# A change to a kernel

A Trainium2 kernel in raw Bass. Each change is traced through the code before it is run; then its result is given, and at the end why.

## The inputs

The reference program's inputs, by name, type and shape:

~~~text
x: float32 [100000, 48]
src: int32 [25000]
dst: int32 [25000]
edge_attr_40: float32 [25000, 40]
edge_weight: float32 [25000]
node_type_119: int32 [100000]
node_vec: float32 [100000]
L0_gnn_W1: float32 [48, 40]
L0_gnn_b1: float32 [48]
L0_gnn_W2: float32 [48, 48]
L0_gnn_b2: float32 [48]
L0_gnn_emb: float32 [119, 32]
L0_gnn_adaptW: float32 [32, 32]
L0_gnn_gamma: float32 [48]
L0_gnn_beta: float32 [48]
~~~

## The kernel

This version passes the check below. Parts that the changes do not touch are left out, as marked.

~~~python
from contextlib import ExitStack
import concourse.bass as bass
from concourse import mybir
ALU = mybir.AluOpType
ACT = mybir.ActivationFunctionType
BF16 = mybir.dt.bfloat16
F32 = mybir.dt.float32
I32 = mybir.dt.int32
AX_X = mybir.AxisListType.X
P = 128
N = 100000
H = 48
E = 25000
R_ATTR = 40
NZ = 119
G = 32
CUTOFF = 6.0
EPS = 1e-5
TOT_MIN = 1e-8
C = 4
EC = C * P
A = 2
B = C // A
NCH = -(-E // EC)
EPAD = NCH * EC
NT = NCH * C
RING = 4
PEEL = RING + 1
TG = 10
AHEAD = 13
TAIL = 4
ARING = 3
PACE = 3
BLOCKS = C * (C + 1) // 2
W = H + 2
S = H + 2
TRASH = N
LOADS = 10
PAD_ROW = N + 2 * P
SUM_J = 784
SUM_ROWS = P * SUM_J
CLEAR_J = 56
CLEARS = SUM_J // CLEAR_J
assert SUM_ROWS > PAD_ROW and SUM_J % CLEAR_J == 0
ZK = 4
ZR = ZK * P
ZW = -(-N // ZR)
NJ = N // P
REST = N - NJ * P
XJ = NJ + 1
CJ = 17
CA = 10
XP = 9
TRING = 4
NST = XJ // CJ
TPEEL = 10
assert (NST - TPEEL) % 12 == 0
ARENA = 14744
BK = 65
assert NST * CJ == XJ
XLOOP = (NCH - PEEL) * CJ
CLEAR_ROW = 700
SETUP_ROW = 680
FREE_PIECE = SETUP_ROW // CJ
SET_PHASE = 10
SET_VTS = 44
SET_TOTAL = 50
TRAIL = 9
FIRST = 13
OC = 12
OC_END = (8, 0)
GA = 9
ZRING = 3
UNROLL = 12
SPLIT = ((0, CA), (CA, CJ))
LAST = 6
def gnn_resnorm(nc, x, table, src_row, dst_col, src_col, weight, attr, z_rows, z_before, w1, b1, w2, emb_t, adapt_t,
                gamma, beta, out):
    sums = nc.dram_tensor("sums", (SUM_ROWS, S), F32, kind="Internal").ap()
    ctx = ExitStack()
    with ctx:
        def sb(name, shape, dt):
            return ctx.enter_context(nc.sbuf_tensor(name, shape, dt))
        def sem(name):
            return ctx.enter_context(nc.semaphore(name))
        def bank(name):
            return ctx.enter_context(nc.psum_tensor(name, [P, 512], F32))
        xc = sb("xc", [P, XJ, H], F32)
        late = xc[:, :, :].rearrange("p j k -> p (j k)")
        clear = late[:, CLEAR_ROW * H:CLEAR_ROW * H + CLEAR_J * S]
        assert CLEAR_ROW * H + CLEAR_J * S <= NJ * H
        def early(n, at, dt=F32, parts=P):
            a = late[0:parts, SETUP_ROW * H + at:SETUP_ROW * H + at + n]
            assert SETUP_ROW * H + at + n <= CLEAR_ROW * H
            return a if dt == F32 else a.bitcast(dt)
        srci = early(NT, 0, I32)
        embs, vts = early(NZ, NT, parts=G), early(NZ, NT + NZ, parts=G)
# ... lines 98 to 101 left out
        def carve(n, dt=F32, parts=P):
            size = n if dt != BF16 else -(-n // 2)
            at[0] += size
            assert at[0] <= ARENA
            a = arena[0:parts, at[0] - size:at[0]]
            return (a if dt == F32 else a.bitcast(dt))[:, 0:n]
        def carve3(j, k, dt=F32, parts=P):
            return carve(j * k, dt, parts).rearrange("p (j k) -> p j k", k=k)
        row = [carve(EC, I32) for _ in range(RING)]
# ... lines 111 to 153 left out
        xg_at = at[0]
        xg = carve3(XJ, 1)
        at[0] = 0
        agg_all = carve3(TRING * CJ, S)
        agg_t = [agg_all[:, q * CJ:(q + 1) * CJ, :] for q in range(TRING)]
        y_t = [carve3(CJ, H) for _ in range(TRING)]
        z_t = [carve3(CJ, H) for _ in range(TRING)]
        sq = carve3(2 * CJ, H)
        vsum = [carve3(CJ, 1) for _ in range(TRING)]
        assert at[0] <= xg_at
        gam = sb("gam", [P, 1, H], F32)
        bet = sb("bet", [P, 1, H], F32)
        bsum = sb("bsum", [P, 1, 1], F32)
        eps = sb("eps", [P, 1], F32)
        spare = sb("spare", [P, 1], F32)
        identf = sb("identf", [P, P], F32)
        mean_w = sb("mean_w", [P, P], F32)
        ones = sb("ones", [BK, P], BF16)
        bet_k = sb("bet_k", [BK, 1, H], BF16)
        ss = sb("ss", [P, 2 * CJ, 1], F32)
        sd = sb("sd", [P, 2 * CJ, 1], F32)
        rs = [sb(f"rs{n}", [P, 2 * CJ, 1], F32) for n in range(2)]
        bet_part = sb("bet_part", [P, 1, H], BF16)
        ps = [ctx.enter_context(nc.psum_tensor(f"ps{n}", [P, 2, 512], F32)) for n in range(4)]
        p_type, p_hid = ps[0][:, 0, :], ps[0][:, 1, :]
        p_gate, p_pair = ps[1][:, 0, :], ps[1][:, 1, :]
        p_agg = ps[2][:, 0, :]
        p_gx = ps[2][:, 1, 0:XP * H].rearrange("p (j k) -> p j k", k=H)
        p_xs = ps[2][:, 1, XP * H:XP * H + CJ].rearrange("p (j k) -> p j k", k=1)
        p_ms = ps[2][:, 1, XP * H + CJ:XP * H + CJ + C].rearrange("p (j k) -> p j k", k=1)
        p_gc = ps[2][:, 1, 512 - H:512].rearrange("p (j k) -> p j k", k=H)
        assert XP * H + CJ + C <= 512 - H
        p_look = [ps[3][:, n, :] for n in range(2)]
        p_z = ps
        p_gam = ps[ZRING][:, 0, 64:64 + H].rearrange("p (j k) -> p j k", j=1)
        p_rm = ps[ZRING][:, 0, 128:128 + 2 * CJ].rearrange("p (j k) -> p j k", k=1)
        p_vr = ps[ZRING][:, 1, 64:64 + 2 * CJ].rearrange("p (j k) -> p j k", k=1)
        p_vx = [ps[ZRING][:, 1, 128 + 64 * n:128 + 64 * n + 2 * CJ].rearrange("p (j k) -> p j k", k=1) for n in range(2)]
        p_rt = [ps[ZRING][:, n, 0:2 * CJ].rearrange("p (j k) -> p j k", k=1) for n in range(2)]
        s_w = sem("s_w")
        s_x = sem("s_x")
        s_xp = [sem(f"s_xp{r}") for r in range(RING)]
        s_clear = sem("s_clear")
        s_zero = sem("s_zero")
# ... lines 198 to 201 left out
        s_sc = sem("s_sc")
# ... lines 203 to 227 left out
        s_moved = sem("s_moved")
        s_idx = sem("s_idx")
        s_m1 = sem("s_m1")
        s_m2 = sem("s_m2")
        s_msg = sem("s_msg")
        s_ag = sem("s_ag")
        s_ev = sem("s_ev")
        s_xs = sem("s_xs")
        s_xd = sem("s_xd")
        s_gx = sem("s_gx")
        s_xg = sem("s_xg")
        s_gm = sem("s_gm")
        s_mv = sem("s_mv")
        s_agg = [sem(f"s_agg{q}") for q in range(TRING)]
        s_out = [sem(f"s_out{q}") for q in range(TRING)]
        s_rm, s_rt, s_t, s_y, s_q1, s_q2, s_ss, s_sd, s_rs, s_u, s_v, s_vs, s_z, s_o, s_op = (
            sem(n) for n in ("s_rm", "s_rt", "s_t", "s_y", "s_q1", "s_q2", "s_ss", "s_sd", "s_rs", "s_u", "s_v", "s_vs",
                             "s_z", "s_o", "s_op"))
        s_gam, s_vd = sem("s_gam"), sem("s_vd")
        s_vr, s_vx = sem("s_vr"), sem("s_vx")
        block = ctx.enter_context(nc.Block())
        def nth(c, first, ring, each):
            if isinstance(c, int):
                return (c // ring + 1) * each
            return (c - first % ring) * (each // ring) + each
        def row_z(q, a, b):
            n = int(a >= CA)
            return p_z[q][:, n, (a - n * CA) * H:(b - n * CA) * H].rearrange("p (j k) -> p j k", k=H)
        def outs(f):
            return OC_END[f - NST] if f >= NST - 2 else OC
        def turns(eng, body):
            for n in range(TPEEL):
                body(n, n, lambda lag, n=n: n >= lag)
            with eng.Fori(0, (NST - TPEEL) // UNROLL - 1) as i:
                for k in range(UNROLL):
                    body(i * UNROLL + (TPEEL + k), TPEEL + k, lambda lag: True)
            for n in range(NST - UNROLL, NST + LAST):
                body(n, n, lambda lag, n=n: n - lag < NST)
        @block.sync
        def _(sp):
# ... lines 268 to 270 left out
            def load(c):
                r = c % RING
                if c >= RING:
                    sp.wait_ge(s_mask, c - (RING - 1))
                    sp.wait_ge(s_ab, c - (RING - 1))
                    sp.wait_ge(s_g1, c - (RING - 1))
                sp.dma_start(row[r][:, :], src_row[c:c + 1, :].partition_broadcast(P).rearrange("p a k -> p (a k)")).then_inc(s_row[r], 16)
                sp.dma_start(att[r], attr[c:c + 1].rearrange("a r k -> (a r) k")).then_inc(s_row[r], 16)
# ... lines 279 to 283 left out
            sp.wait_ge(s_clear, 2)
            sp.wait_ge(s_w, 16 * LOADS)
            sp.wait_ge(s_src, 16)
            for n in range(2):
                sp.dma_start(sums_p[:, n * CLEAR_J * S:(n + 1) * CLEAR_J * S], clear).then_inc(s_zero, 16)
            for c in range(2, RING):
                load(c)
            for n in range(2, CLEARS):
                sp.dma_start(sums_p[:, n * CLEAR_J * S:(n + 1) * CLEAR_J * S], clear).then_inc(s_zero, 16)
            for k in range(NCH - PEEL):
                if k >= PACE:
                    sp.wait_ge(s_pool, k - PACE + 1)
                if k + RING < NCH:
                    load(k + RING)
                if k == FREE_PIECE:
                    sp.wait_ge(s_zero, 16 * CLEARS)
                    sp.wait_ge(s_set, SET_TOTAL)
                lo = k * CJ
                sp.dma_start(xc[:, lo:lo + CJ, :], x_v[:, lo:lo + CJ, :]).then_inc(s_xp[k % RING], 16)
            load(NCH - 1)
            sp.wait_ge(s_xpad, 1)
            sp.dma_start(xc[:, XLOOP:NJ, :], x_v[:, XLOOP:NJ, :]).then_inc(s_x, 16)
            sp.dma_start(xc[0:REST, NJ, :], x[NJ * P:N, :]).then_inc(s_x, 16)
            sums_v = sums[0:NJ * P, :].rearrange("(p j) c -> p j c", p=P)
            out_v = out[0:NJ * P, :].rearrange("(p j) c -> p j c", p=P)
            sp.wait_ge(s_sc, NCH * 64)
            sp.wait_ge(s_gp, NCH)
            sp.wait_ge(s_ag, NCH)
            def fetch(k, f):
                q = f % TRING
                if f >= TRING:
                    sp.wait_ge(s_t, k - (TRING - 1))
                    sp.wait_ge(s_vr, k - (TRING - 1))
                for a, b in ((0, CJ // 2), (CJ // 2, CJ)):
                    sp.dma_start(agg_t[q][:, a:b, :], sums_v[:, bass.ds(k * CJ + a, b - a), :]).then_inc(s_agg[q], 16)
            def store(k, f):
                sp.wait_ge(s_o, k + 1)
                sp.wait_ge(s_op, k + 1)
                sp.dma_start(out_v[:, bass.ds(k * CJ, CJ), :], z_t[f % TRING]).then_inc(s_out[f % TRING], 16)
            first = FIRST
            for k in range(first):
                fetch(k, k)
                if k >= TRAIL:
                    store(k - TRAIL, k - TRAIL)
            last = NST - 1
            assert (last - first) % TRING == 0
            with sp.Fori(0, (last - first) // TRING) as i:
                for k in range(TRING):
                    fetch(i * TRING + (first + k), first + k)
                    store(i * TRING + (first + k - TRAIL), first + k - TRAIL)
            q = last % TRING
            sp.wait_ge(s_t, last - (TRING - 1))
            sp.wait_ge(s_vr, last - (TRING - 1))
            sp.dma_start(agg_t[q][:, 0:CJ - 1, :], sums_v[:, last * CJ:NJ, :]).then_inc(s_agg[q], 16)
            sp.dma_start(agg_t[q][0:REST, CJ - 1, :], sums[NJ * P:N, :]).then_inc(s_agg[q], 16)
            for k in range(last - TRAIL, last):
                store(k, k)
            sp.wait_ge(s_op, NST)
            sp.dma_start(out_v[:, last * CJ:NJ, :], z_t[q][:, 0:CJ - 1, :]).then_inc(s_out[q], 16)
            sp.dma_start(out[NJ * P:N, :], z_t[q][0:REST, CJ - 1, :]).then_inc(s_out[q], 16)
            for r in range(TRING):
                sp.wait_ge(s_out[r], 16 * (1 + len(range(r, NST, TRING)) + (r == q)))
        @block.gpsimd
        def _(pool):
            nc.gpsimd.memset(ident[:, :], 0.0).then_inc(s_cst, 1)
            nc.gpsimd.memset(flip[:, :], -1.0).then_inc(s_cst, 1)
            nc.gpsimd.iota(lane[:, :], [[0, 1]], base=0, channel_multiplier=-1,
                           allow_small_or_imprecise_dtypes=True).then_inc(s_cst, 1)
            nc.gpsimd.iota(types[:, :], [[2, NZ]], base=0, channel_multiplier=0,
                           allow_small_or_imprecise_dtypes=True).then_inc(s_cst, 1)
            nc.gpsimd.iota(trash[:, :].rearrange("p (g b) -> p g b", b=2), [[0, NT // 2], [P, 2]], base=TRASH,
                           channel_multiplier=1, allow_small_or_imprecise_dtypes=True).then_inc(s_cst, 1)
            nc.gpsimd.iota(nodes[:, :], [[1, ZW]], base=0, channel_multiplier=0,
                           allow_small_or_imprecise_dtypes=True).then_inc(s_cst, 1)
            nc.gpsimd.iota(edge[:, :], [[-P * ZW, ZK]], base=0, channel_multiplier=-ZW,
                           allow_small_or_imprecise_dtypes=True).then_inc(s_cst, 1)
            pool.wait_ge(s_cst, 7)
            nc.gpsimd.affine_select(out=flip[:, :], in_=flip[:, :], compare_op=ALU.not_equal, fill=1.0,
                                    base=0, pattern=[[P, ZK]], channel_multiplier=1).then_inc(s_cst, 1)
            nc.gpsimd.affine_select(out=ident[:, :], in_=ident[:, :], compare_op=ALU.not_equal, fill=1.0,
                                    base=0, pattern=[[-1, P]], channel_multiplier=1).then_inc(s_cst, 1)
            pool.wait_ge(s_tri, 1)
            nc.gpsimd.affine_select(out=tri[:, (C - 1) * P:C * P], in_=tri[:, (C - 1) * P:C * P], compare_op=ALU.is_ge, fill=0.0,
                                    base=0, pattern=[[-1, P]], channel_multiplier=1).then_inc(s_cst, 1)
            def gather(g):
                c, t = g // C, g % C
                r = c % TG
                if g == 0:
                    pool.wait_ge(s_col, 16)
                if t == 0 and c >= TG:
                    pool.wait_ge(s_msg, c - (TG - 1))
                pool.indirect_dma_start(tg[r][:, t, :], None, table, bass.IndirectOffsetOnAxis(
                    ap=cols[:, g:g + 1], axis=0)).then_inc(s_tg[r], 16)
            def scatter(c):
                r, q = c % RING, c % ARING
                pool.wait_ge(s_ev, c + 1)
                pool.wait_ge(s_idx, c + 1)
                if c == 0:
                    pool.wait_ge(s_zero, 16 * CLEARS)
                else:
                    pool.wait_ge(s_sc, c * 16 * C)
                pool.sem_inc(s_pool, 1)
                for t in range(C):
                    pool.indirect_dma_start(sums, bass.IndirectOffsetOnAxis(ap=idx[r][:, t:t + 1], axis=0),
                                            agg[q][:, t, :], None, compute_op=ALU.add).then_inc(s_sc, 16)
            first = AHEAD * C
            for g in range(first):
                gather(g)
            spread = NCH - TAIL
            for c in range(NCH):
                scatter(c)
                if c < spread:
                    for g in range(first + (NT - first) * c // spread, first + (NT - first) * (c + 1) // spread):
                        gather(g)
            def turn_t(n, f, on):
                if on(1):
                    k, q = n - 1, (f - 1) % TRING
                    pool.wait_ge(s_t, k + 1)
                    nc.gpsimd.tensor_tensor(y_t[q], y_t[q], xc[:, bass.ds(k * CJ, CJ), :], ALU.add).then_inc(s_y, 1)
                if on(3):
                    k, q = n - 3, (f - 3) % TRING
                    pool.wait_ge(s_u, k + 1)
                    nc.gpsimd.tensor_tensor(y_t[q][:, 0:GA, :], y_t[q][:, 0:GA, :], gam[:, :, :].broadcast_to([P, GA, H]),
                                            ALU.mult).then_inc(s_v, 1)
                if on(2):
                    k, q = n - 2, (f - 2) % TRING
                    pool.wait_ge(s_rs, n - 1)
                    nc.gpsimd.tensor_tensor(y_t[q], y_t[q], rs[f % 2][:, 0:CJ, :].broadcast_to([P, CJ, H]),
                                            ALU.mult).then_inc(s_u, 1)
            turns(pool, turn_t)
        @block.scalar
        def _(act):
# ... lines 416 to 423 left out
            act.dma_start(gam[:, 0, :], gamma.partition_broadcast(P).rearrange("p a k -> p (a k)")).then_inc(s_w, 16)
            act.dma_start(bet[:, 0, :], beta.partition_broadcast(P).rearrange("p a k -> p (a k)")).then_inc(s_w, 16)
            act.wait_ge(s_set, SET_PHASE)
            nc.scalar.activation(tf[:, :], ph[:, :], ACT.Sin, scale=6.283185).then_inc(s_sin, 1)
            act.wait_ge(s_w, 16 * LOADS)
            act.wait_ge(s_set, SET_TOTAL)
            def compare(c, f, ks):
                if 0 in ks:
                    act.wait_ge(s_row[f % RING], nth(c, f, RING, 32))
                    if f >= 2:
                        act.wait_ge(s_look, 2 * (c - 1))
                for k in ks:
                    last = nc.scalar.activation(above[f % 2][:, k, :], row[f % RING], ACT.Sign, bias=edge[:, k:k + 1])
                if ZK - 1 in ks:
                    last.then_inc(s_ab, 1)
            def one_hot(c, f):
                act.wait_ge(s_bc, c + 1)
                nc.scalar.activation(apart, p_type[:, 0:EC], ACT.Abs, bias=lane).then_inc(s_apart, 1)
                act.wait_ge(s_apart, c + 1)
                if f >= 1:
                    act.wait_ge(s_aa, c)
                nc.scalar.activation(onehot, apart, ACT.Relu, scale=-1.0, bias=1.0).then_inc(s_oh, 1)
            def layer(c, f):
                act.wait_ge(s_g1, c + 1)
                if f >= 1:
                    act.wait_ge(s_g2, c)
                nc.scalar.activation(hid[0:A * H, :], p_hid[0:A * H, 0:B * P], ACT.Silu, bias=b1s).then_inc(s_si, 1)
            def gates(c, f):
                act.wait_ge(s_g2, c + 1)
                act.wait_ge(s_wb, c + 1)
                if f >= 1:
                    act.wait_ge(s_m1, c)
                for t in range(C):
                    last = nc.scalar.activation(gated[:, t, :], p_gate[:, t * H:(t + 1) * H], ACT.Identity,
                                                scale=wj_a[:, t:t + 1], bias=wb_a[:, t:t + 1])
                last.then_inc(s_gp, 1)
            def evacuate(c, f):
                act.wait_ge(s_ag, c + 1)
                if f >= ARING:
                    act.wait_ge(s_sc, (c - (ARING - 1)) * 16 * C)
                nc.scalar.activation(agg[f % ARING], p_agg[:, 0:C * S].rearrange("p (t k) -> p t k", k=S),
                                     ACT.Copy).then_inc(s_ev, 1)
            def turn(c, f, more=True):
                if more:
                    compare(c + 1, f + 1, (0, 1))
                    one_hot(c + 1, f + 1)
                    layer(c + 1, f + 1)
                    compare(c + 1, f + 1, (2,))
                gates(c, f)
                if f >= 1:
                    evacuate(c - 1, f - 1)
                if more:
                    compare(c + 1, f + 1, (3,))
# ... lines 477 to 484 left out
            def scaled(f, h, a, b):
                q = f % TRING
                for j in range(a, b):
                    last = nc.scalar.activation(z_t[q][:, j, :], row_z(f % ZRING, j, j + 1)[:, 0, :], ACT.Copy,
                                                scale=rs[h][:, CJ + j, :])
                return last
            def turn_t(n, f, on):
                if on(6):
                    act.wait_ge(s_rs, n - 2)
                    act.wait_ge(s_out[(f - 6) % TRING], nth(n - 6, f - 6, TRING, 16))
                    act.wait_ge(s_op, n - 5)
                    if f < NST + 5:
                        scaled(f - 6, (f - 1) % 2, 0, outs(f - 6)).then_inc(s_o, 1)
                if on(2) or on(5):
                    a, b = 0 if on(2) else CJ, 2 * CJ if on(5) else CJ
                    act.wait_ge(s_ss, n - 1)
                    if f >= 3:
                        act.wait_ge(s_rs, n - 2)
                    nc.scalar.activation(sd[:, a:b, :], ss[:, a:b, :], ACT.Sqrt, scale=1.0 / H, bias=eps[:, :]).then_inc(s_sd, 1)
                if on(4):
                    k, q = n - 4, (f - 4) % TRING
                    act.wait_ge(s_z, k + 1)
                    for a, b in SPLIT:
                        last = nc.scalar.activation(sq[:, CJ + a:CJ + b, :], row_z((f - 4) % ZRING, a, b), ACT.Square)
                    last.then_inc(s_q2, 1)
                if on(1):
                    k, q = n - 1, (f - 1) % TRING
                    act.wait_ge(s_y, k + 1)
                    nc.scalar.activation(sq[:, 0:CJ, :], y_t[q], ACT.Square).then_inc(s_q1, 1)
            turns(act, turn_t)
        @block.vector
        def _(dve):
            done = [0]
            def link(ins):
                done[0] += 1
                ins.then_inc(s_set, 1)
                dve.wait_ge(s_set, done[0])
            V = nc.vector
            V.memset(tri[:, :], 1.0).then_inc(s_tri, 1)
            V.memset(clear[:, 0:CLEAR_J * S // 2], 0.0).then_inc(s_clear, 1)
            V.memset(xc[:, NJ, :], 0.0).then_inc(s_xpad, 1)
            link(V.memset(eps[:, :], EPS))
            V.memset(clear[:, CLEAR_J * S // 2:CLEAR_J * S], 0.0).then_inc(s_clear, 1)
# ... lines 528 to 532 left out
            link(V.tensor_copy(tf[:, :], ti[:, :]))
            link(V.scalar_tensor_tensor(ph[:, :], ph[:, :], 0.25, tf[:, :], ALU.add, ALU.subtract))
            link(V.tensor_scalar(tf[:, :], ph[:, :], 0.5, None, ALU.is_gt))
            link(V.tensor_tensor(ph[:, :], ph[:, :], tf[:, :], ALU.subtract))
            link(V.tensor_scalar(tf[:, :], ph[:, :], -0.5, None, ALU.is_lt))
            link(V.tensor_tensor(ph[:, :], ph[:, :], tf[:, :], ALU.add))
            assert done[0] == SET_PHASE
            link(V.tensor_copy(srcf[:, :], srci[:, :]))
            dve.wait_ge(s_cst, 10)
            link(V.memset(ones[:, :], 1.0))
            link(V.tensor_copy(identf[:, :], ident[:, :]))
            link(V.tensor_scalar(mean_w[:, :], ident[:, :], -1.0 / H, None, ALU.mult))
            dve.wait_ge(s_sin, 1)
            link(V.tensor_scalar(zcol[:, :], srcf[:, :], 1.0 / ZW, None, ALU.mult))
            link(V.tensor_copy(ti[:, :], zcol[:, :]))
            link(V.tensor_copy(ph[:, :], ti[:, :]))
            link(V.scalar_tensor_tensor(zcol[:, :], ph[:, :], -float(ZW), srcf[:, :], ALU.mult, ALU.add))
            link(V.tensor_scalar(ph[:, :], zcol[:, :], 0.0, float(ZW), ALU.is_lt, ALU.mult))
            link(V.tensor_tensor(zcol[:, :], zcol[:, :], ph[:, :], ALU.add))
            link(V.tensor_scalar(ph[:, :], zcol[:, :], float(ZW), float(ZW), ALU.is_ge, ALU.mult))
            link(V.tensor_tensor(zcol[:, :], zcol[:, :], ph[:, :], ALU.subtract))
            link(V.tensor_scalar(edge[:, :], edge[:, :], 0.5, None, ALU.add))
            for k in range(ZK):
                link(V.scalar_tensor_tensor(zdiff[:, k, :], z_bef[:, k, :], flip[:, k:k + 1], z_own[:, k, :], ALU.mult, ALU.add))
            link(V.tensor_tensor(trash[:, :], trash[:, :], srcf[:, :], ALU.subtract))
            link(V.reduce_sum(bsum[:, :, :], gam[:, :, :], axis=AX_X))
            link(V.scalar_tensor_tensor(p_gc, bsum[:, :, :].broadcast_to([P, 1, H]), -1.0 / H, gam[:, :, :], ALU.mult, ALU.add))
            link(V.reduce_sum(bsum[:, :, :], bet[:, :, :], axis=AX_X))
            link(V.scalar_tensor_tensor(bet[:, :, :], bsum[:, :, :].broadcast_to([P, 1, H]), -1.0 / H, bet[:, :, :], ALU.mult, ALU.add))
            link(V.memset(bet_k[:, :, :], 0.0))
            for n in range(3):
                link(V.tensor_copy(bet_part[:, :, :], bet[:, :, :]))
                link(V.tensor_copy(bet_k[32 * n:32 * n + 1, :, :], bet_part[32 * n:32 * n + 1, :, :]))
                if n < 2:
                    link(V.tensor_tensor(bet[:, :, :], bet[:, :, :], bet_part[:, :, :], ALU.subtract))
            link(V.tensor_scalar(tf[:, :], tf[:, :], 0.5, 0.5, ALU.mult, ALU.add))
            link(V.scalar_tensor_tensor(cw[:, :], wt[:, :], CUTOFF, tf[:, :], ALU.is_lt, ALU.mult))
            dve.wait_ge(s_vt, 1)
            link(V.tensor_copy(vts[:, :], p_hid[0:G, 0:NZ]))
            s_vts = done[0]
            dve.wait_ge(s_pair0, 1)
            link(V.tensor_copy(prest[:, :], p_pair[0:NZ, 0:NZ]))
            for n in range(3):
                link(V.tensor_copy(pair[n][:, :], prest[:, :]))
                if n < 2:
                    link(V.tensor_tensor(prest[:, :], prest[:, :], pair[n][:, :], ALU.subtract))
            assert done[0] == SET_TOTAL and s_vts == SET_VTS
            def partner(c, f):
                dve.wait_ge(s_tg[f % TG], (c // TG + 1) * 64)
                if f >= 1:
                    dve.wait_ge(s_bc, c)
                V.tensor_copy(zb, tg[f % TG][:, :, H + 1].bitcast(I32)).then_inc(s_zb, 1)
            def select(c, f, g):
                dve.wait_ge(s_look, c * 2 + (g + 1))
                for b in range(2):
                    t = 2 * g + b
                    last = V.scalar_tensor_tensor(p_look[g][:, b * ZW:(b + 1) * ZW], nodes[:, :], zcol[:, bass.ds(c * C + t, 1)],
                                                  p_look[g][:, b * ZW:(b + 1) * ZW], ALU.is_equal, ALU.mult,
                                                  accum_out=z2[:, t:t + 1])
                last.then_inc(s_found, 1)
            def compare(c, f, g):
                q, r = f % 2, f % RING
                if g == 0:
                    dve.wait_ge(s_row[r], nth(c, f, RING, 32))
                    if f >= 2:
                        dve.wait_ge(s_ag, c - 1)
# ... lines 599 to 605 left out
                if g == 1:
                    last.then_inc(s_mask, 1)
            def project(lo, n, m, part, done=None):
                if part == 0:
                    dve.wait_ge(s_xd, n + 1)
                    dve.wait_ge(s_mv, done)
                    if m > n:
                        dve.wait_ge(s_xg, 2 * m)
                    V.tensor_tensor(p_gx, xc[:, bass.ds(lo, XP), :], p_gc.broadcast_to([P, XP, H]), ALU.mult).then_inc(s_gx, 1)
                elif part == 1:
                    dve.wait_ge(s_gx, 2 * m + 1)
                    V.reduce_sum(xg[:, bass.ds(lo, XP), :], p_gx, axis=AX_X).then_inc(s_xg, 1)
                elif part == 2:
                    dve.wait_ge(s_xg, 2 * m + 1)
                    V.tensor_tensor(p_gx[:, 0:CJ - XP, :], xc[:, bass.ds(lo + XP, CJ - XP), :],
                                    p_gc.broadcast_to([P, CJ - XP, H]), ALU.mult).then_inc(s_gx, 1)
                else:
                    dve.wait_ge(s_gx, 2 * m + 2)
                    V.reduce_sum(xg[:, bass.ds(lo + XP, CJ - XP), :], p_gx[:, 0:CJ - XP, :], axis=AX_X).then_inc(s_xg, 1)
            def chunk(c, f, more=True):
                r, w = f % RING, f % TG
                held = f >= PEEL
                n = c - PEEL
                if more:
                    partner(c + 1, f + 1)
                select(c, f, 0)
                if held:
                    project(n * CJ, n, n, 0, c)
                compare(c, f, 0)
# ... lines 635 to 639 left out
                dve.wait_ge(s_aa, c + 1)
                dve.wait_ge(s_found, c * 2 + 2)
                for t in range(C):
                    last = V.scalar_tensor_tensor(p_pair[:, t * NZ:(t + 1) * NZ], types[:, :], z2[:, t:t + 1],
                                                  p_pair[:, t * NZ:(t + 1) * NZ], ALU.is_equal, ALU.mult,
                                                  accum_out=adapt[:, t:t + 1])
                last.then_inc(s_ad, 1)
                if held:
                    project(n * CJ, n, n, 3)
                if f >= 1:
                    dve.wait_ge(s_gp, c)
                V.tensor_tensor(wj_a[:, :], cw[:, bass.ds(c * C, C)], tg[w][:, :, H], ALU.mult).then_inc(s_wj, 1)
                dve.wait_ge(s_wj, c + 1)
                dve.wait_ge(s_ad, c + 1)
                V.tensor_tensor(wb_a[:, :], wj_a[:, :], adapt[:, :], ALU.mult).then_inc(s_wb, 1)
                piece = f >= PEEL - 1 and more
                if piece:
                    lo = (c - (PEEL - 1)) * CJ
                    dve.wait_ge(s_xp[f % RING], (c // RING) * 16)
                    V.reduce_sum(p_xs, xc[:, bass.ds(lo, CJ), :], axis=AX_X).then_inc(s_xs, 1)
                compare(c, f, 1)
                dve.wait_ge(s_mask, c + 1)
                V.scalar_tensor_tensor(moved[:, :], cnt[:, :], 1.5, trash[:, bass.ds(c * C, C)],
                                       ALU.is_gt, ALU.mult).then_inc(s_moved, 1)
                dve.wait_ge(s_gp, c + 1)
                V.tensor_tensor(msg[:, :, :], gated[:, :, :], tg[w][:, :, 0:H], ALU.mult).then_inc(s_m1, 1)
                dve.wait_ge(s_moved, c + 1)
                if f >= RING:
                    dve.wait_ge(s_sc, (c - (RING - 1)) * 16 * C)
                V.tensor_tensor(idx[r][:, :], moved[:, :], srcf[:, bass.ds(c * C, C)], ALU.add).then_inc(s_idx, 1)
                if f >= 1:
                    dve.wait_ge(s_ag, c)
# ... lines 672 to 675 left out
                if f >= 1:
                    dve.wait_ge(s_mv, c)
                V.tensor_tensor(p_gx[:, 0:C, :], msg[:, :, :], p_gc.broadcast_to([P, C, H]), ALU.mult).then_inc(s_gm, 1)
                V.reduce_sum(p_ms, msg[:, :, :], axis=AX_X).then_inc(s_m2, 1)
                if piece:
                    dve.wait_ge(s_xs, c - (PEEL - 2))
                    V.scalar_tensor_tensor(xc[:, bass.ds(lo, CJ), :], p_xs.broadcast_to([P, CJ, H]), -1.0 / H,
                                           xc[:, bass.ds(lo, CJ), :], ALU.mult, ALU.add).then_inc(s_xd, 1)
                dve.wait_ge(s_gm, c + 1)
                V.reduce_sum(rhs[:, :, H + 1:S], p_gx[:, 0:C, :], axis=AX_X).then_inc(s_mv, 1)
                dve.wait_ge(s_m2, c + 1)
                V.scalar_tensor_tensor(rhs[:, :, 0:H], p_ms.broadcast_to([P, C, H]), -1.0 / H,
                                       msg[:, :, :], ALU.mult, ALU.add).then_inc(s_msg, 1)
            partner(0, 0)
            for c in range(NCH - 1):
                chunk(c, c)
            chunk(NCH - 1, NCH - 1, more=False)
            dve.wait_ge(s_x, 32)
            lo = XLOOP
            V.reduce_sum(xsum[:, :, :], xc[:, lo:XJ, :], axis=AX_X).then_inc(s_xs, 1)
            dve.wait_ge(s_xs, NCH - PEEL + 1)
            V.scalar_tensor_tensor(xc[:, lo:XJ, :], xsum[:, :, :].broadcast_to([P, XJ - lo, H]), -1.0 / H,
                                   xc[:, lo:XJ, :], ALU.mult, ALU.add).then_inc(s_xd, 1)
            for i in range(2):
                for part in range(4):
                    project(XLOOP + i * CJ, NCH - PEEL, NCH - PEEL + i, part, NCH)
            def turn_t(n, f, on):
                single = on(0) and f < 2
                fresh = f % 2 == 1 and on(-1)
                pair = f >= 2 and f % 2 == 0 and on(0)
                def total(k, g, a, b):
                    r = (g - g % 2) % TRING
                    for i in range(a, b):
                        dve.wait_ge(s_agg[r + i], nth(k, g, TRING, 32))
                    if g >= 1:
                        dve.wait_ge(s_rt, k)
                    V.tensor_scalar(p_rm[:, a * CJ:b * CJ, :], agg_all[:, (r + a) * CJ:(r + b) * CJ, H:H + 1], TOT_MIN, None,
                                    ALU.max).then_inc(s_rm, b - a)
                def invert(k, g, a, b):
                    h = g // 2 % 2
                    dve.wait_ge(s_rm, k + (b - a))
                    if g >= 4:
                        dve.wait_ge(s_t, k - 2)
                        dve.wait_ge(s_vr, k - 2)
                    V.reciprocal(p_rt[h][:, a * CJ:b * CJ, :], p_rm[:, a * CJ:b * CJ, :]).then_inc(s_rt, b - a)
                def column(k, g, a, b):
                    r, h = (g - g % 2) % TRING, g // 2 % 2
                    dve.wait_ge(s_rt, k + (b - a))
                    if g >= 1:
                        dve.wait_ge(s_vx, k)
                    V.tensor_tensor(p_vr[:, a * CJ:b * CJ, :], agg_all[:, (r + a) * CJ:(r + b) * CJ, H + 1:S],
                                    p_rt[h][:, a * CJ:b * CJ, :], ALU.mult).then_inc(s_vr, b - a)
                def projected(k, g, a, b):
                    h = g // 2 % 2
                    dve.wait_ge(s_vr, k + (b - a))
                    if g == 0:
                        dve.wait_ge(s_xg, 2 * (NCH - PEEL + 2))
                    if g >= 4:
                        dve.wait_ge(s_vs, k - 2)
                    V.tensor_tensor(p_vx[h][:, a * CJ:b * CJ, :], xg[:, bass.ds(k * CJ, (b - a) * CJ), :],
                                    p_vr[:, a * CJ:b * CJ, :], ALU.add).then_inc(s_vx, b - a)
                if single:
                    total(n, f, f, f + 1)
                    invert(n, f, f, f + 1)
                def sums():
                    if on(2) or on(5):
                        a, b = 0 if on(2) else CJ, 2 * CJ if on(5) else CJ
                        if on(2):
                            dve.wait_ge(s_q1, n - 1)
                        if on(5):
                            dve.wait_ge(s_q2, n - 4)
                        if f >= 3:
                            dve.wait_ge(s_sd, n - 2)
                        V.reduce_sum(ss[:, a:b, :], sq[:, a:b, :], axis=AX_X).then_inc(s_ss, 1)
                def product():
                    if on(0):
                        q, h, i = f % TRING, f // 2 % 2, f % 2
                        dve.wait_ge(s_rt, n + 1)
                        if f >= TRING:
                            dve.wait_ge(s_z, n - (TRING - 1))
                        V.tensor_tensor(y_t[q], agg_t[q][:, :, 0:H],
                                        p_rt[h][:, i * CJ:(i + 1) * CJ, :].broadcast_to([P, CJ, H]), ALU.mult).then_inc(s_t, 1)
                        if f == 1:
                            V.tensor_copy(p_gam, gam[:, :, :]).then_inc(s_gam, 1)
# ... lines 760 to 780 left out
                if on(5):
                    k, q = n - 5, (f - 5) % TRING
                    dve.wait_ge(s_rs, n - 1)
                    dve.wait_ge(s_out[q], nth(k, f - 5, TRING, 16))
                    o = outs(f - 5)
                    for a, b in SPLIT:
# ... lines 787 to 814 left out
        def _(pe):
            mm = nc.tensor.matmul
            pe.wait_ge(s_w, 16 * LOADS)
            mm(p_hid[0:G, 0:NZ], adps[:, :], embs[:, :], start=True, stop=True).then_inc(s_vt, 1)
            pe.wait_ge(s_set, SET_VTS)
            mm(p_pair[0:NZ, 0:NZ], vts[:, :], embs[:, :], start=True, stop=True).then_inc(s_pair0, 1)
            pe.wait_ge(s_set, SET_TOTAL)
            pe.wait_ge(s_cst, 10)
            def spread(c, f):
                pe.wait_ge(s_zb, c + 1)
                if f >= 1:
                    pe.wait_ge(s_apart, c)
                for t in range(C):
                    last = mm(p_type[:, t * P:(t + 1) * P], zb[:, t:t + 1].broadcast_to([P, P]), ident[:, :],
                              start=True, stop=True)
                last.then_inc(s_bc, 1)
            def layer1(c, f):
                pe.wait_ge(s_row[f % RING], nth(c, f, RING, 32))
                if f >= 1:
                    pe.wait_ge(s_si, c)
                pe.sem_inc(s_pe, 1)
                mm(p_hid[0:A * H, 0:B * P], w1s, att[f % RING], start=True, stop=True).then_inc(s_g1, 1)
            def pairs(c, f):
                pe.wait_ge(s_oh, c + 1)
                if f >= 1:
                    pe.wait_ge(s_ad, c)
                for t in range(C):
                    for n in range(3):
                        last = mm(p_pair[:, t * NZ:(t + 1) * NZ], onehot[0:NZ, t * P:(t + 1) * P], pair[n],
                                  start=(n == 0), stop=(n == 2))
                last.then_inc(s_aa, 1)
            def layer2(c, f):
                pe.wait_ge(s_si, c + 1)
                if f >= 1:
                    pe.wait_ge(s_gp, c)
                for b in range(B):
                    last = mm(p_gate[:, b * A * H:(b + 1) * A * H], hid[:, b * P:(b + 1) * P], w2s,
                              start=True, stop=True)
                last.then_inc(s_g2, 1)
            def lookup(c, f):
                pe.wait_ge(s_ab, c + 1)
                for g in range(2):
                    if f >= 1:
                        pe.wait_ge(s_found, 2 * c - (1 - g))
                    for b in range(2):
                        t = 2 * g + b
                        for k in range(ZK):
                            last = mm(p_look[g][:, b * ZW:(b + 1) * ZW], above[f % 2][:, k, t * P:(t + 1) * P],
                                      zdiff[:, k, :], start=(k == 0), stop=(k == ZK - 1))
                    last.then_inc(s_look, 1)
            def group(c, f):
                pe.wait_ge(s_msg, c + 1)
                if f >= 1:
                    pe.wait_ge(s_ev, c)
                mk = mask[f % 2]
                for k in range(C):
                    for t in range(k, C):
                        o = (t * (t + 1) // 2 + k) * P
                        last = mm(p_agg[:, k * S:(k + 1) * S], mk[:, o:o + P], rhs[:, t, :], start=(t == k), stop=(t == C - 1))
                last.then_inc(s_ag, 1)
            def turn(c, f, more=True):
                if more:
                    spread(c + 1, f + 1)
                    layer1(c + 1, f + 1)
                if f >= 1:
                    group(c - 1, f - 1)
                if more:
                    pairs(c + 1, f + 1)
                    layer2(c + 1, f + 1)
                    lookup(c + 1, f + 1)
# ... lines 885 to 888 left out
            lookup(0, 0)
            for c in range(NCH - 1):
                turn(c, c)
            turn(NCH - 1, NCH - 1, more=False)
            group(NCH - 1, NCH - 1)
            def turn_t(n, f, on):
                if not on(4):
                    return
                k, q, w = n - 4, (f - 4) % TRING, (f - 4) % ZRING
                if f - 4 >= ZRING:
                    pe.wait_ge(s_o, k - (ZRING - 1))
                    pe.wait_ge(s_op, k - (ZRING - 1))
                    pe.sem_inc(s_pe, 1)
                for a, b in SPLIT:
                    mm(row_z(w, a, b), ones[:, :], bet_k[:, :, :].broadcast_to([BK, b - a, H]), start=True, stop=False)
                    mm(row_z(w, a, b), identf[:, :], xc[:, bass.ds(k * CJ + a, b - a), :], start=False, stop=False)
                pe.wait_ge(s_vs, k + 1)
                pe.sem_inc(s_pe, 1)
                for a, b in SPLIT:
                    mm(row_z(w, a, b), mean_w[:, :], vsum[q][:, a:b, :].broadcast_to([P, b - a, H]), start=False, stop=False)
                pe.wait_ge(s_v, k + 1)
                pe.wait_ge(s_vd, k + 1)
                pe.sem_inc(s_pe, 1)
                for a, b in SPLIT:
                    last = mm(row_z(w, a, b), identf[:, :], y_t[q][:, a:b, :], start=False, stop=True)
                last.then_inc(s_z, 1)
            turns(pe, turn_t)
def kernel(x, src, dst, edge_attr_40, edge_weight, node_type_119, node_vec, L0_gnn_W1, L0_gnn_b1, L0_gnn_W2, L0_gnn_b2,
           L0_gnn_emb, L0_gnn_adaptW, L0_gnn_gamma, L0_gnn_beta):
# ... lines 918 to 920 left out
    def padded(a, fill):
        rows = np.full((EPAD - E,) + a.shape[1:], fill, a.dtype)
        return np.concatenate([np.asarray(a), rows])
# ... lines 924 to 938 left out
    arrays = {
# ... lines 940 to 950 left out
        "in_b1": np.tile(np.asarray(L0_gnn_b1), A).reshape(A * H, 1),
# ... lines 952 to 959 left out
    args = [nc.dram_tensor(k, a.shape, mybir.dt.from_np(a.dtype), kind="ExternalInput").ap() for k, a in arrays.items()]
    out = nc.dram_tensor("out", (N, H), F32, kind="ExternalOutput").ap()
# ... lines 962 to 965 left out
~~~

## The check

Each version is built for the chip and then run in the instruction-level simulator with its race detector on. The run must end, and the outputs must be finite and agree with the reference within bounds. A version can fail by a data race, a semaphore race, a deadlock, NaN or inf, wrong values, a read of memory that it has not written, or a refusal by the build. The simulator fills memory that was never written with NaN and refuses most reads of bytes that still belong to an earlier tile. The race detector takes semaphore waits and drains, with what follows from them, as order. Queue order serves between TensorE's matmuls and transposes, except in the row-tile case below; on another engine it does not order a compute instruction's write after an earlier compute instruction's read, whatever the distance. It also counts as data races, when nothing orders them, two engines on one PSUM bank and 32-partition quadrant, reads included; two matmuls from different row tiles of one tiling mode into one bank and quadrant; and two Pool instructions in which different Q7 cores both read or both write the same 16 partitions, the cores being counted from each operand's start partition. A wait on an engine's compute instruction covers its earlier compute instructions. Most reads of SBUF or PSUM bytes last written under another tensor's name are refused, padding included.

## Change 1, to the kernel above

~~~diff
--- before.py
+++ after.py
@@ -52,30 +52,34 @@
 CA = 10
 XP = 9
 TRING = 4
+QRING = 2
+KEPT = 5
+SHIFT = 7
+PIECES = NCH - PEEL + 1
 NST = XJ // CJ
 TPEEL = 10
 assert (NST - TPEEL) % 12 == 0
 ARENA = 14744
-BK = 65
 assert NST * CJ == XJ
 XLOOP = (NCH - PEEL) * CJ
 CLEAR_ROW = 700
 SETUP_ROW = 680
 FREE_PIECE = SETUP_ROW // CJ
 SET_PHASE = 10
-SET_VTS = 44
-SET_TOTAL = 50
+SET_VTS = 34
+SET_TOTAL = 40
 TRAIL = 9
 FIRST = 13
 OC = 12
 OC_END = (8, 0)
-GA = 9
+GA = 8
 ZRING = 3
 UNROLL = 12
 SPLIT = ((0, CA), (CA, CJ))
 LAST = 6
 def gnn_resnorm(nc, x, table, src_row, dst_col, src_col, weight, attr, z_rows, z_before, w1, b1, w2, emb_t, adapt_t,
                 gamma, beta, out):
+    plain = nc.dram_tensor("plain", (P * XJ, H), F32, kind="Internal").ap()
     sums = nc.dram_tensor("sums", (SUM_ROWS, S), F32, kind="Internal").ap()
     ctx = ExitStack()
     with ctx:
@@ -160,6 +164,7 @@
         z_t = [carve3(CJ, H) for _ in range(TRING)]
         sq = carve3(2 * CJ, H)
         vsum = [carve3(CJ, 1) for _ in range(TRING)]
+        x_q = [carve3(CJ, H) for _ in range(QRING)]
         assert at[0] <= xg_at
         gam = sb("gam", [P, 1, H], F32)
         bet = sb("bet", [P, 1, H], F32)
@@ -168,12 +173,9 @@
         spare = sb("spare", [P, 1], F32)
         identf = sb("identf", [P, P], F32)
         mean_w = sb("mean_w", [P, P], F32)
-        ones = sb("ones", [BK, P], BF16)
-        bet_k = sb("bet_k", [BK, 1, H], BF16)
         ss = sb("ss", [P, 2 * CJ, 1], F32)
         sd = sb("sd", [P, 2 * CJ, 1], F32)
         rs = [sb(f"rs{n}", [P, 2 * CJ, 1], F32) for n in range(2)]
-        bet_part = sb("bet_part", [P, 1, H], BF16)
         ps = [ctx.enter_context(nc.psum_tensor(f"ps{n}", [P, 2, 512], F32)) for n in range(4)]
         p_type, p_hid = ps[0][:, 0, :], ps[0][:, 1, :]
         p_gate, p_pair = ps[1][:, 0, :], ps[1][:, 1, :]
@@ -181,6 +183,7 @@
         p_gx = ps[2][:, 1, 0:XP * H].rearrange("p (j k) -> p j k", k=H)
         p_xs = ps[2][:, 1, XP * H:XP * H + CJ].rearrange("p (j k) -> p j k", k=1)
         p_ms = ps[2][:, 1, XP * H + CJ:XP * H + CJ + C].rearrange("p (j k) -> p j k", k=1)
+        p_bc = ps[2][:, 0, 512 - H:512].rearrange("p (j k) -> p j k", k=H)
         p_gc = ps[2][:, 1, 512 - H:512].rearrange("p (j k) -> p j k", k=H)
         assert XP * H + CJ + C <= 512 - H
         p_look = [ps[3][:, n, :] for n in range(2)]
@@ -234,6 +237,9 @@
         s_ev = sem("s_ev")
         s_xs = sem("s_xs")
         s_xd = sem("s_xd")
+        s_xw = [sem(f"s_xw{r}") for r in range(RING)]
+        s_xb = sem("s_xb")
+        s_xq = [sem(f"s_xq{r}") for r in range(QRING)]
         s_gx = sem("s_gx")
         s_xg = sem("s_xg")
         s_gm = sem("s_gm")
@@ -290,6 +296,13 @@
                 load(c)
             for n in range(2, CLEARS):
                 sp.dma_start(sums_p[:, n * CLEAR_J * S:(n + 1) * CLEAR_J * S], clear).then_inc(s_zero, 16)
+            plain_v = plain.rearrange("(p j) c -> p j c", p=P)
+            def keep(p):
+                lo, hi = p * CJ, (p + 1) * CJ if p < PIECES - 1 else XJ
+                sp.wait_ge(s_xd, p + 1)
+                if p >= RING:
+                    sp.wait_ge(s_xw[p % RING], 16 * (p // RING))
+                sp.dma_start(plain_v[:, lo:hi, :], xc[:, lo:hi, :]).then_inc(s_xw[p % RING], 16)
             for k in range(NCH - PEEL):
                 if k >= PACE:
                     sp.wait_ge(s_pool, k - PACE + 1)
@@ -300,15 +313,21 @@
                     sp.wait_ge(s_set, SET_TOTAL)
                 lo = k * CJ
                 sp.dma_start(xc[:, lo:lo + CJ, :], x_v[:, lo:lo + CJ, :]).then_inc(s_xp[k % RING], 16)
+                if k >= KEPT:
+                    keep(k - KEPT)
             load(NCH - 1)
             sp.wait_ge(s_xpad, 1)
             sp.dma_start(xc[:, XLOOP:NJ, :], x_v[:, XLOOP:NJ, :]).then_inc(s_x, 16)
             sp.dma_start(xc[0:REST, NJ, :], x[NJ * P:N, :]).then_inc(s_x, 16)
+            for p in range(NCH - PEEL - KEPT, PIECES):
+                keep(p)
             sums_v = sums[0:NJ * P, :].rearrange("(p j) c -> p j c", p=P)
             out_v = out[0:NJ * P, :].rearrange("(p j) c -> p j c", p=P)
-            sp.wait_ge(s_sc, NCH * 64)
             sp.wait_ge(s_gp, NCH)
             sp.wait_ge(s_ag, NCH)
+            for r in range(RING):
+                sp.wait_ge(s_xw[r], 16 * len(range(r, PIECES, RING)))
+            sp.wait_ge(s_sc, NCH * 64)
             def fetch(k, f):
                 q = f % TRING
                 if f >= TRING:
@@ -316,6 +335,10 @@
                     sp.wait_ge(s_vr, k - (TRING - 1))
                 for a, b in ((0, CJ // 2), (CJ // 2, CJ)):
                     sp.dma_start(agg_t[q][:, a:b, :], sums_v[:, bass.ds(k * CJ + a, b - a), :]).then_inc(s_agg[q], 16)
+            def source(k, f):
+                if f >= QRING:
+                    sp.wait_ge(s_y, k - (QRING - 1))
+                sp.dma_start(x_q[f % QRING], plain_v[:, bass.ds(k * CJ, CJ), :]).then_inc(s_xq[f % QRING], 16)
             def store(k, f):
                 sp.wait_ge(s_o, k + 1)
                 sp.wait_ge(s_op, k + 1)
@@ -323,6 +346,10 @@
             first = FIRST
             for k in range(first):
                 fetch(k, k)
+                if k < QRING:
+                    source(k, k)
+                if k >= 2 * QRING:
+                    source(k - QRING, k - QRING)
                 if k >= TRAIL:
                     store(k - TRAIL, k - TRAIL)
             last = NST - 1
@@ -330,12 +357,15 @@
             with sp.Fori(0, (last - first) // TRING) as i:
                 for k in range(TRING):
                     fetch(i * TRING + (first + k), first + k)
+                    source(i * TRING + (first + k - QRING), first + k - QRING)
                     store(i * TRING + (first + k - TRAIL), first + k - TRAIL)
             q = last % TRING
             sp.wait_ge(s_t, last - (TRING - 1))
             sp.wait_ge(s_vr, last - (TRING - 1))
             sp.dma_start(agg_t[q][:, 0:CJ - 1, :], sums_v[:, last * CJ:NJ, :]).then_inc(s_agg[q], 16)
             sp.dma_start(agg_t[q][0:REST, CJ - 1, :], sums[NJ * P:N, :]).then_inc(s_agg[q], 16)
+            for k in range(last - QRING, last + 1):
+                source(k, k)
             for k in range(last - TRAIL, last):
                 store(k, k)
             sp.wait_ge(s_op, NST)
@@ -399,7 +429,8 @@
                 if on(1):
                     k, q = n - 1, (f - 1) % TRING
                     pool.wait_ge(s_t, k + 1)
-                    nc.gpsimd.tensor_tensor(y_t[q], y_t[q], xc[:, bass.ds(k * CJ, CJ), :], ALU.add).then_inc(s_y, 1)
+                    pool.wait_ge(s_xq[(f - 1) % QRING], nth(k, f - 1, QRING, 16))
+                    nc.gpsimd.tensor_tensor(y_t[q], y_t[q], x_q[(f - 1) % QRING], ALU.add).then_inc(s_y, 1)
                 if on(3):
                     k, q = n - 3, (f - 3) % TRING
                     pool.wait_ge(s_u, k + 1)
@@ -539,7 +570,6 @@
             assert done[0] == SET_PHASE
             link(V.tensor_copy(srcf[:, :], srci[:, :]))
             dve.wait_ge(s_cst, 10)
-            link(V.memset(ones[:, :], 1.0))
             link(V.tensor_copy(identf[:, :], ident[:, :]))
             link(V.tensor_scalar(mean_w[:, :], ident[:, :], -1.0 / H, None, ALU.mult))
             dve.wait_ge(s_sin, 1)
@@ -558,13 +588,7 @@
             link(V.reduce_sum(bsum[:, :, :], gam[:, :, :], axis=AX_X))
             link(V.scalar_tensor_tensor(p_gc, bsum[:, :, :].broadcast_to([P, 1, H]), -1.0 / H, gam[:, :, :], ALU.mult, ALU.add))
             link(V.reduce_sum(bsum[:, :, :], bet[:, :, :], axis=AX_X))
-            link(V.scalar_tensor_tensor(bet[:, :, :], bsum[:, :, :].broadcast_to([P, 1, H]), -1.0 / H, bet[:, :, :], ALU.mult, ALU.add))
-            link(V.memset(bet_k[:, :, :], 0.0))
-            for n in range(3):
-                link(V.tensor_copy(bet_part[:, :, :], bet[:, :, :]))
-                link(V.tensor_copy(bet_k[32 * n:32 * n + 1, :, :], bet_part[32 * n:32 * n + 1, :, :]))
-                if n < 2:
-                    link(V.tensor_tensor(bet[:, :, :], bet[:, :, :], bet_part[:, :, :], ALU.subtract))
+            link(V.scalar_tensor_tensor(p_bc, bsum[:, :, :].broadcast_to([P, 1, H]), -1.0 / H, bet[:, :, :], ALU.mult, ALU.add))
             link(V.tensor_scalar(tf[:, :], tf[:, :], 0.5, 0.5, ALU.mult, ALU.add))
             link(V.scalar_tensor_tensor(cw[:, :], wt[:, :], CUTOFF, tf[:, :], ALU.is_lt, ALU.mult))
             dve.wait_ge(s_vt, 1)
@@ -622,6 +646,11 @@
                 else:
                     dve.wait_ge(s_gx, 2 * m + 2)
                     V.reduce_sum(xg[:, bass.ds(lo + XP, CJ - XP), :], p_gx[:, 0:CJ - XP, :], axis=AX_X).then_inc(s_xg, 1)
+            def shift(p):
+                lo, hi = p * CJ, (p + 1) * CJ if p < PIECES - 1 else XJ
+                dve.wait_ge(s_xw[p % RING], 16 * (p // RING + 1))
+                dve.wait_ge(s_gx, 2 * (p + 1) if p < PIECES - 1 else 2 * (p + 2))
+                V.tensor_tensor(xc[:, lo:hi, :], xc[:, lo:hi, :], p_bc.broadcast_to([P, hi - lo, H]), ALU.add).then_inc(s_xb, 1)
             def chunk(c, f, more=True):
                 r, w = f % RING, f % TG
                 held = f >= PEEL
@@ -646,6 +675,8 @@
                 last.then_inc(s_ad, 1)
                 if held:
                     project(n * CJ, n, n, 3)
+                if f >= SHIFT:
+                    shift(c - SHIFT)
                 if f >= 1:
                     dve.wait_ge(s_gp, c)
                 V.tensor_tensor(wj_a[:, :], cw[:, bass.ds(c * C, C)], tg[w][:, :, H], ALU.mult).then_inc(s_wj, 1)
@@ -699,6 +730,8 @@
             for i in range(2):
                 for part in range(4):
                     project(XLOOP + i * CJ, NCH - PEEL, NCH - PEEL + i, part, NCH)
+            for p in range(NCH - SHIFT, PIECES):
+                shift(p)
             def turn_t(n, f, on):
                 single = on(0) and f < 2
                 fresh = f % 2 == 1 and on(-1)
@@ -899,9 +932,10 @@
                     pe.wait_ge(s_o, k - (ZRING - 1))
                     pe.wait_ge(s_op, k - (ZRING - 1))
                     pe.sem_inc(s_pe, 1)
+                if f == 4:
+                    pe.wait_ge(s_xb, PIECES)
                 for a, b in SPLIT:
-                    mm(row_z(w, a, b), ones[:, :], bet_k[:, :, :].broadcast_to([BK, b - a, H]), start=True, stop=False)
-                    mm(row_z(w, a, b), identf[:, :], xc[:, bass.ds(k * CJ + a, b - a), :], start=False, stop=False)
+                    mm(row_z(w, a, b), identf[:, :], xc[:, bass.ds(k * CJ + a, b - a), :], start=True, stop=False)
                 pe.wait_ge(s_vs, k + 1)
                 pe.sem_inc(s_pe, 1)
                 for a, b in SPLIT:
~~~

### Trace

**1. The diff in order.**
- Constants: QRING=2, KEPT=5, SHIFT=7, PIECES=NCH-PEEL+1. BK goes, SET_VTS becomes 34, SET_TOTAL 40, GA 8.
- DRAM `plain` [P*XJ, H]; arena ring `x_q`, two slots.
- `ones`, `bet_k` and `bet_part` go.
- `p_bc` is `ps[2][:, 0, 464:512]`, in PSUM.
- Semaphores `s_xw[4]`, `s_xb`, `s_xq[2]`.
- SP: `keep` stores centred x pieces to `plain`; extra waits before the tail; `source` reads them back.
- Pool adds `x_q` instead of `xc`.
- DVE setup: ten linked instructions go, and centred beta lands in `p_bc`.
- DVE: `shift` adds `p_bc` to `xc` inside `chunk` and after the last pieces.
- PE: one wait on `s_xb`, the beta matmul goes, and the identity matmul takes `start=True`.

**2. Sizes.** NCH=49, NT=196, NJ=781, REST=32, XJ=782, NST=46, XLOOP=748, PIECES=45. Pieces 0 to 43 are 17 columns wide, and piece 44 is 748:782, 34 columns. All of `xc` is covered once.

**3. Do the setup counts match?** One `ones` memset, one `bet_k` memset, and in the loop 3·2 copies plus 2 subtractions make 10. 44-10=34 and 50-10=40, and both removals lie before `s_vts`. The two asserts hold.

**4. Arena.** `agg_all` 3400, `y_t` 3264, `z_t` 3264, `sq` 1632, `vsum` 68, `x_q` 1632: 13260 floats. `xg_at` is at most 14744-782=13962. Its exact value rests on lines left out, so the total cannot be closed. Nothing printed shows an overflow.

**5. Can `keep` and `shift` stall each other?** Piece p is centred in chunk p+4 (`s_xd` = p+1). `keep(p)` is issued at k=p+5, after `s_pool >= k-2` and `load(k+4)`, whose mask wait is k+1. For p=0, k=5: the mask wait is 6, meaning chunk 5 has masked; `s_xd` 1 comes from chunk 4. `shift(0)` in chunk 7 waits for `s_xw[0] >= 16`. SP at k=5 needs nothing past chunk 5, so there is no cycle. Middle, p=20: chunk 27 waits for `s_xw[0]` 96, and SP k=25 needs mask 26. Last: the loop keeps 0 to 38, the tail 39 to 44. `load(48)` waits for mask 45, and `shift(41)` in chunk 48 needs `s_xd` 42 from chunk 45. `shift(42..44)` follow the final `s_xd` 45. No deadlock.

**6. Is `xc` safe under `shift`?** The DMA read of piece p is closed by `s_xw[p % RING] >= 16*(p//RING+1)`. Only one DMA at a time uses each semaphore, because `keep` waits for the previous one. The projection read is closed by `s_gx` 2(p+1). For piece 44 that is 92, the sum of 2·44 and 2·2. PE reads only after `s_xb` 45.

**7. `plain` and `x_q`.** SP waits for all four `s_xw` totals before any `source`. The sources run 0 and 1, then 2 to 10 for k=4 to 12, then 11 to 42 in eight loop trips, then 43, 44, 45. Each is issued once. Slot reuse waits for `s_y >= k-1`, which is Pool's read of k-2. `nth` gives 16, 16, 32, 32, matching the increments. Column 781 on partitions 32 and up is covered by the `s_xpad` memset, so `plain` has no unwritten row. Values hold too: Pool adds x without beta, and PE adds x with beta.

**8. PE accumulation.** The identity matmul per split with `start=True` covers the same `row_z` columns as the removed beta matmul. The two splits lie in different banks (n=0 and n=1), so neither clears the other's bits.

**9. Who else uses the bank of `p_bc`?** `p_agg = ps[2][:, 0, :]` is that same 2 KiB bank. `group` writes columns 0:200 there from PE, and `evacuate` reads them from ACT. Columns 464:512 are disjoint and `start=True` keeps data, so the values survive. The Trainium skill's PSUM page, though, states that two engines on one bank and quadrant collide even at disjoint columns. Earlier, DVE's work in `ps[2]` such as `p_gx` and `p_gc` was in bank 1. The setup write of `p_bc` precedes `s_set` 40, which PE awaits before any group.

**10. Is `shift` in chunk c ordered against `group(c-1)`?** Take c=7, `shift(0)`. PE order: turn 6 issues `group(5)`, `pairs(7)`, `layer2(7)`, `lookup(7)`; turn 7 issues `spread(8)`, `layer1(8)`, `group(6)`. `group(6)` waits for `s_msg >= 7`, met at the end of DVE chunk 6, and `s_ev >= 6`. `spread(8)` needs `s_zb` 9, given by `partner(8)` at the start of chunk 7, and `s_apart` 8. `layer1(8)` needs `s_si` 8. None comes after `shift(0)`, so PE may enter `group(6)` first or during it.

**11. The other direction.** Before `shift(0)` DVE has waited for `s_ag >= 6` in `compare(7,7,0)`, which is `group(5)`, and for `s_aa >= 8`, which is `pairs(7)`, queued before `group(6)`. `s_look` 16 likewise. The `s_xw` wait leads back to SP k=5, whose waits are `s_pool` 3, mask, `s_ab` and `s_g1` 6, and `s_xd` 1; none reaches `group(6)`. The `dve.wait_ge(s_ag, c)` that would cover it stands after `compare(c, f, 1)`, later than `shift`. The deciding neighbours are partly left out (lines 599 to 605, 635 to 639), and no printed wait supplies the order.

**12. ACT on that bank.** `evacuate(5)` precedes `compare(7,7,(3,))`, hence `s_ab`, `lookup(7)` and `s_look`, so it is ordered before `shift(0)`. `evacuate(6)` follows `gates(7)`, which needs `s_wb` 8, issued after `shift(0)` on DVE; that wait covers the earlier instruction. ACT closes; PE does not.

**13. After the loop.** `shift(42)` to `shift(44)` have no `s_ag` 49 wait either, so `group(48)` is a second unordered pair in the same bank.

**14. Weighing.** Counts, rings, slots and arithmetic hold. The one fault is DVE reading `p_bc` in bank 0 of `ps[2]` with nothing ordering it against PE's `group(c-1)`, from chunk 7 on. It is found by order rather than by timing, and comes before any output. The forecast is a bank conflict counted as a data race.

Verdict before the run: it fails with a data race (chance of passing: 5 in 100).

### Result

The version failed with a data race.

~~~text
PsumBankConflict: PSUM bank conflict (core 0): DVE READ(ps2) and the earlier PE WRITE(ps2) both use PSUM bank 4, partitions 0-31, and nothing orders them: the earlier instruction is PE instruction #357 and engine DVE is only synchronized with PE instructions through #342.
Prior Instruction I-9129 :  PE Matmult out=[dt.float32@ps2_set+150:[[1024, 128], [1, 50]]] in=[dt.float32@arena_set+11196:[[14744, 128], [1, 50]], dt.float32@arena_set+4480:[[14744, 128], [1, 128]]] start_tensor_calc=True stop_tensor_calc=True tile_size=(128, 128) tile_position=(0, 0)  update:S[s_ag]++1
Current Instruction I-5021 : DVE TensorTensor wait:S[s_gx]>=2 out=[dt.float32@xc_set:[[37536, 128], [1, 816]]] in=[dt.float32@xc_set:[[37536, 128], [1, 816]], dt.float32@ps2_set+464:[[1024, 128], [0, 17], [1, 48]]] op=AluOpType.add  update:S[s_xb]++1
~~~

## Trying a fix

Steps 9 to 11 found it: `shift(0)`, I-5021, reads `ps2` column 464 in bank 4 beside `group(6)`'s unordered I-9129, PE #357; DVE reaches #342. Move `p_bc` to SBUF `bet`, which also cures step 13 and needs no `s_ag` or final `s_ev` wait.

~~~diff
--- before.py
+++ after.py
@@ -184,5 +184,5 @@
         p_xs = ps[2][:, 1, XP * H:XP * H + CJ].rearrange("p (j k) -> p j k", k=1)
         p_ms = ps[2][:, 1, XP * H + CJ:XP * H + CJ + C].rearrange("p (j k) -> p j k", k=1)
-        p_bc = ps[2][:, 0, 512 - H:512].rearrange("p (j k) -> p j k", k=H)
+        p_bc = bet[:, :, :]
         p_gc = ps[2][:, 1, 512 - H:512].rearrange("p (j k) -> p j k", k=H)
         assert XP * H + CJ + C <= 512 - H
~~~

`shift` now touches only SBUF, so neither `group` nor `evacuate` shares a bank with it. The setup write into `bet` is the in-place form of the passing kernel, still linked, and takes no new space. `SET_VTS` and `SET_TOTAL` stay right. What remains is a fault hidden so far: `x_q` overlaying arena tiles whose carving is left out, or the new `plain` traffic. The printed waits cover both, so a pass is likely. Chance of passing: 86 in 100.

The patched version passed the check.

The run confirms that `shift` reading SBUF passes the check; it was not run on a chip. The patch cures the fault, adds no wait and gives up only the PSUM home of centred beta, so `shift` now reads two SBUF operands. The other place to mend is the waits: `s_ag` before `shift` in `chunk`, and `s_ag` and `s_ev` before the tail. The forecast's words that the printed waits cover `x_q` lean on carving left out.

## Why change 1 failed

The rule is that two engines must not be on one PSUM bank and quadrant at once, even at disjoint columns, so something has to order their accesses; it comes from the message and the Trainium skill's PSUM page. Before the change centred beta stayed in SBUF, and the printed DVE work in `ps[2]` kept to the other bank.

A chip can be harmed: the page measures a VectorE read overlapping a TensorE write there as `PSUM_COLLISION`, and colliding readers mostly get wrong data.

The trace in hindsight. Steps 9 to 11 decided it, and the message confirms both ends of the gap.

Step 12 is too wide in "ACT closes". That holds for the shifts inside `chunk`; for `shift(42)` to `shift(44)` no printed wait covers `evacuate(47)`, since `s_gp` 49 comes from `gates(48)`, issued before it. Step 13 names only `group(48)`. These tail pairs are likely faults, not run alone, and the patched version has none of them because `p_bc` is no longer in PSUM.

The other numbers recount correctly. Step 4 left the arena open and step 11 leaned partly on left-out lines; the patched version's pass settles the first, the message the second for `shift(0)`.

To carry over. When a constant moves into spare columns of a PSUM bank, list every engine that uses that bank and check each new read against the waits already passed at that point, in the loop and again in the tail after it.
